# A change to a kernel

A Trainium2 kernel in raw Bass. Each change is traced through the code before it is run; then its result is given, and at the end why.

## The inputs

From the reference program:

~~~python
kernel_name = 'mk_conv_preact_d2_conv_nhwc1024_r4_466555'
~~~

The reference program's inputs, by name, type and shape:

~~~text
x: float32 [32, 16, 16, 256]
L0_conv_Wq: float32 [256, 256]
L0_conv_Wk: float32 [256, 256]
L0_conv_Wv: float32 [256, 256]
L0_conv_bv: float32 [256]
L0_conv_Wo: float32 [256, 256]
L0_conv_bo: float32 [256]
L0_conv_logit_scale: float32 [16, 1, 1]
L0_conv_cpb_w1: float32 [128, 2]
L0_conv_cpb_b1: float32 [128]
L0_conv_cpb_w2: float32 [16, 128]
L1_conv_Wq_lb: float32 [8, 16, 256]
L1_conv_Wk_lb: float32 [8, 16, 256]
L1_conv_Wv_lb: float32 [8, 16, 256]
L1_conv_Wq_la: float32 [8, 16, 256]
L1_conv_Wk_la: float32 [8, 16, 256]
L1_conv_Wv_la: float32 [8, 16, 256]
L1_conv_Wo: float32 [256, 256]
~~~

## The kernel

This version passes the check below. Parts that the changes do not touch are left out, as marked.

~~~python
import math
from contextlib import ExitStack
import numpy as np
import concourse.bass as bass
from concourse import mybir
F32 = mybir.dt.float32
BF16 = mybir.dt.bfloat16
I32 = mybir.dt.int32
ALU = mybir.AluOpType
ACT = mybir.ActivationFunctionType
AX_X = mybir.AxisListType.X
AX_XY = mybir.AxisListType.XY
P = 128
SIDE = 16
TOKENS = SIDE * SIDE
WIN = 8
WTOK = WIN * WIN
HALF = WTOK // 2
SHIFT = 4
CH = 256
CT = CH // P
HEADS = 16
DIM = CH // HEADS
# ... lines 24 to 26 left out
COL = 32
QUADS = P // COL
# ... lines 29 to 38 left out
class Image:
# ... lines 40 to 42 left out
    def plus(self, n):
        return Image(self.pair, self.offset + n)
    def exists(self):
        return not isinstance(self.pair, int) or self.pair * 2 + self.offset >= 0
    def among(self, images):
        return not isinstance(self.pair, int) or self.pair * 2 + self.offset < images
    def index(self, n=0):
        return self.pair * 2 + (self.offset + n)
    def count(self, per, n=None):
        return self.pair * (2 * per) + (self.offset * per + (per if n is None else n))
    def dmas(self, n):
        return self.pair * (16 * n) + 16 * n * (self.offset // 2 + 1)
def wait(eng, sem, value):
    if not (isinstance(value, int) and value <= 0):
        eng.wait_ge(sem, value)
def wait_alone(eng, sem, value):
    if not (isinstance(value, int) and value <= 0):
        eng.wait_ge(sem, value)
        if not isinstance(value, int):
            eng.nop(nofuse=True)
def pipeline(eng, images, stages, lags, once=(None, None)):
    low, high = lags
    first_pair = (2 - low + 1) // 2
    last_pair = (images - 1 - high - 1) // 2
    pairs = range(first_pair, last_pair + 1)
    def step(s):
        if s == once[0]:
            once[1]()
        for stage, lag, *past in stages:
            if 0 <= s + lag < images + len(past):
                stage(Image(0, s + lag))
    if len(pairs) < 2:
        for s in range(-high, images - low):
            step(s)
        return
    for s in range(-high, 2 * pairs[0]):
        step(s)
    with eng.Fori(pairs[0], pairs[-1] + 1) as pair:
        for k in range(2):
            for stage, lag, *_ in stages:
                stage(Image(pair, k + lag))
    for s in range(2 * pairs[-1] + 2, images - low):
        step(s)
# ... lines 86 to 92 left out
def relative_points():
# ... lines 94 to 97 left out
    return rel.astype(np.float32).reshape(2, 2, HALF, WTOK).transpose(0, 2, 1, 3).reshape(2, WTOK * WTOK)
def build_network(nc, xr, out, given):
    images = xr.shape[1]
    scratch = nc.dram_tensor("scratch_heads", [2, 2, TOKENS // DIM, DIM, HEADS * DIM], F32).ap()
    with ExitStack() as shared:
        def sb(name, shape, dt=F32, ctx=shared):
            return ctx.enter_context(nc.sbuf_tensor(name, shape, dt))
        X = sb("X", [P, images + 1, CT, TOKENS])
        stats2 = sb("stats2", [P, images, CT, 6])
        probs = [sb(f"probs{k}", [P, 6144]) for k in range(2)]
# ... lines 108 to 112 left out
        G = shared.enter_context(nc.psum_tensor("psG", [P, 2048], F32))
        E = shared.enter_context(nc.psum_tensor("psE", [P, 512], F32))
        with ExitStack() as ctx:
            layer0(nc, ctx, images, xr, given, X, stats2, probs, xh, stack, ident, gavg, A, G, E)
        with ExitStack() as ctx:
            layer1(nc, ctx, images, out, given, scratch, X, stats2, probs, xh, stack, ident, gavg, A, G, E)
def layer0(nc, ctx, images, xr, given, X, stats2, probs, xh, stack, ident, gavg, A, G, E):
    def sb(name, shape, dt=F32):
        return ctx.enter_context(nc.sbuf_tensor(name, shape, dt))
    def sem(name):
        return ctx.enter_context(nc.semaphore(name))
    weights = [p[:, 0:WINDOWS * HEADS * HALF] for p in probs]
    prob = [p.rearrange("p (r o w q) -> p r o w q", r=QUADS, o=CT, w=WINDOWS) for p in weights]
    sq = probs[0][:, 2048:3072].rearrange("p (t c) -> p t c", t=TT)
# ... lines 127 to 133 stand in the diff
    across = probs[1][:, 3584:3840].rearrange("p (r o q) -> p r o q", r=QUADS, o=CT)
    wqk = probs[1][:, 5120:6144].rearrange("p (c o) -> p c o", c=CT)
    hidden = [p[:, 0:WTOK * WTOK // 2] for p in probs]
    flat = [stack[k][:, :, :, :].rearrange("p z h t -> p (z h t)").bitcast(F32) for k in range(2)]
    qt = [flat[k][:, 0:512].rearrange("p (o t) -> p o t", o=CT) for k in range(2)]
# ... lines 139 to 148 left out
    ebias = sb("ebias", [P, QUADS, CT, WTOK])
# ... lines 150 to 158 left out
    cm = sb("cm", [P, TT, P])
    ct = sb("ct", [P, TOKENS], BF16)
    vw = [sb(f"vw{k}", [P, WINDOWS, TILE_HEADS, COL]) for k in range(2)]
    ot = sb("ot", [P, CT, TOKENS])
    rd = sb("rd", [P, WTOK])
# ... lines 164 to 185 stand in the diff
    QK_OPS = 3
    def win(w):
        return slice(w * WTOK, (w + 1) * WTOK)
    def own_rows(r):
        return slice(r * COL, (r + 1) * COL)
    c_net, c_in, p_hid, a_hid, p_tab, a_tab, d_tab, a_tab2, tab_in, z_in, p_bz, d_scale, a_scale, d_bz = (
        sem(n) for n in ("c_net", "c_in", "p_hid", "a_hid", "p_tab", "a_tab", "d_tab", "a_tab2", "tab_in", "z_in",
                         "p_bz", "d_scale", "a_scale", "d_bz"))
    region_in, made, p_cm, summed = (sem(n) for n in ("region_in", "made", "p_cm", "summed"))
    net = [(pt, given["points"]), (w1, given["cpb_w1"]), (b1, given["cpb_b1"]), (w2, given["cpb_w2"]),
# ... lines 196 to 202 stand in the diff
        def _(sp):
            for group, done in ((net, c_net), (others, c_in)):
                for dst, src in group:
                    sp.dma_start(dst if isinstance(dst, bass.AP) else dst[:], src).then_inc(done, 16)
            sp.wait_ge(z_in, 2)
            for r in range(QUADS):
                rows = slice(r * COL + SLOTS, r * COL + SLOTS + MASKS)
                sp.dma_start(region_keys[rows, :, :], given["aux"][0:MASKS, 1, 0:4, win(WINDOWS - 1)]).then_inc(region_in, 16)
                sp.dma_start(region_queries[rows, :], given["aux"][0:MASKS, 0, 0, :]).then_inc(region_in, 16)
            def load(i):
                wait_alone(sp, stats, i.plus(-2).count(4, 1))
# ... lines 214 to 220 stand in the diff
            for o in range(CT):
                for c in range(CT):
                    last = nc.tensor.matmul(E[:, o:o + 1], wo[:, c, o * P:(o + 1) * P], bv[:, c:c + 1],
                                            start=(c == 0), stop=(c == CT - 1))
            last.then_inc(p_bz, 1)
# ... lines 226 to 233 left out
            def prepare():
                for q in range(HALF):
                    part, at = divmod(q * P, WTOK * WTOK // 2)
# ... lines 237 to 239 left out
                pe.wait_ge(made, 1)
# ... lines 241 to 243 left out
                pe.wait_ge(made, MADE)
                pe.wait_ge(a_tab, 1)
            def scores(i):
                wait(pe, c_out, i.count(1))
                wait(pe, exp_done, i.plus(-1).count(2))
                if i.plus(3).among(images):
                    wait(pe, gn_chain, i.plus(3).count(3, 1))
                for o in range(CT):
                    for w in range(WINDOWS):
                        for e in range(2):
                            for r in range(QUADS):
                                at = r * 512 + o * TOKENS + w * WTOK
                                nc.tensor.matmul(G[e * WTOK:(e + 1) * WTOK, at:at + WTOK], km[i.k][own_rows(r), o, w, e, :],
                                                 qt[i.k][own_rows(r), o, win(w)], start=(o == 0 and w == 0), stop=False,
                                                 tile_position=(r * COL, e * WTOK), skip_group_check=True)
                for o in range(CT):
                    for e in range(2):
                        for r in range(QUADS):
# ... lines 262 to 265 left out
                            if o == CT - 1 and e == 1:
                                last.then_inc(s_ready, 1)
            def bounds(i):
# ... lines 269 to 272 left out
                for t in range(TT):
                    for o in range(CT):
                        for ww in range(2):
                            for r in range(QUADS):
                                at = r * 512 + t * TOKENS + o * P
                                nc.tensor.matmul(G[ww * WTOK:(ww + 1) * WTOK, at:at + P], qt[i.k][own_rows(r), o, win(2 * t + ww)],
                                                 km[i.k][own_rows(r), o, 2 * t + ww, :, :], start=(t == 0 and o == 0), stop=False,
                                                 tile_position=(r * COL, ww * WTOK), skip_group_check=True)
                for t in range(TT):
                    for ww in range(2):
                        for r in range(QUADS):
                            at = r * 512 + t * TOKENS
                            last = nc.tensor.matmul(G[ww * WTOK:(ww + 1) * WTOK, at:at + TOKENS],
                                                    region_queries[own_rows(r), win(2 * t + ww)], region_keys[own_rows(r), :, :],
                                                    start=False, stop=True, tile_position=(r * COL, ww * WTOK),
                                                    skip_group_check=True)
                            if t == TT - 1 and ww == 1:
                                last.then_inc(max_ready, 1)
            def project_v(i):
                wait(pe, o_out, i.plus(-2).count(1))
                for w in range(WINDOWS):
                    for c in range(CT):
                        for e in range(2):
                            last = nc.tensor.matmul(A[2][e * WTOK:(e + 1) * WTOK, w * P:(w + 1) * P], xh[i.k][:, c, win(w)],
                                                    wv[:, c, :].rearrange("p (n e d) -> p e n d", e=2, d=DIM)[:, e],
                                                    start=(c == 0), stop=(c == CT - 1), tile_position=(0, e * WTOK),
                                                    skip_group_check=True)
                            if w == WINDOWS - 1 and c == CT - 1:
                                last.then_inc(proj_v, 1)
            def output(i):
                wait(pe, o_done, i.count(1))
                for o in range(CT):
                    dst = E[:, o * TOKENS:(o + 1) * TOKENS].rearrange("p (t rr ww c) -> p t ww rr c", t=TT, rr=WIN, ww=2)
# ... lines 306 to 310 left out
                last.then_inc(z_ready, 1)
            def turn(i):
                wait(pe, qkn_done, i.count(2))
                for n in range(2):
                    for o in range(CT):
                        for t in range(TT):
                            last = nc.tensor.transpose(A[n][:, o * TOKENS + t * P:o * TOKENS + (t + 1) * P],
                                                       qkn[:, t, n * CH + o * P:n * CH + (o + 1) * P], ident[:, :])
                    last.then_inc(turned, 1)
# ... lines 320 to 325 stand in the diff
                                                start=(n == 0), stop=(n == 7), tile_position=(0, r * COL), skip_group_check=True)
                        if n == 7:
                            last.then_inc(sums_done, 1)
            def weigh(i):
                wait(pe, v_out, i.count(2))
                if i.plus(1).among(images):
                    wait(pe, v_out, i.plus(1).count(2))
                for o in range(CT):
                    for w in range(WINDOWS):
                        for r in range(QUADS):
                            at = o * TOKENS + w * WTOK
                            last = nc.tensor.matmul(A[2][own_rows(r), at:at + WTOK], vw[i.k][:, w, QUADS * o + r, :],
                                                    prob[i.k][:, r, o, w, :], start=True, stop=True,
                                                    tile_position=(0, r * COL), skip_group_check=True)
                            if o == CT - 1 and w == WINDOWS - 1:
                                last.then_inc(pv_done, 1)
            def project(i, t):
                if t == 0:
                    wait(pe, xh_done, i.count(4))
                wait(pe, qk_out, i.plus(-1).count(QK_OPS, 1 if t == 0 else QK_OPS))
                for c in range(CT):
                    last = nc.tensor.matmul(A[t][:], xh[i.k][:, c, t * P:(t + 1) * P], wqk[:, c, :],
                                            start=(c == 0), stop=(c == CT - 1))
                last.then_inc(proj_qk, 1)
            def turn_c(i):
# ... lines 351 to 353 left out
                last.then_inc(c_turned, 1)
            def groups(i):
                wait(pe, stats, i.count(4))
                if i.plus(-3).among(images):
                    wait(pe, max_done, i.plus(-3).count(2))
# ... lines 359 to 370 stand in the diff
            nc.scalar.activation(scale[:], scale[:], ACT.Exp).then_inc(a_scale, 1)
            for n in range(8):
                act.wait_ge(p_hid, n + 1)
                nc.scalar.activation(hidden[n // 4][:, 512 * (n % 4):512 * (n % 4) + 512], A[n % 3][:], ACT.Relu,
                                     bias=b1[:, 0:1]).then_inc(a_hid, 1)
            act.wait_ge(d_bz, 1)
            act.wait_ge(z_in, ZEROED)
            def finish_table():
                act.wait_ge(p_tab, 1)
                nc.scalar.activation(table, G[:, 0:512], ACT.Exp, scale=-1.0).then_inc(a_tab, 1)
                act.wait_ge(made, MADE)
                act.wait_ge(d_tab, 2)
                by_parity = table.rearrange("p (q o r e) -> p e r o q", q=HALF, o=CT, r=QUADS)
                for half in range(2):
                    rows = slice(half * WTOK, (half + 1) * WTOK)
                    for r in range(QUADS):
# ... lines 387 to 390 left out
                act.wait_ge(a_tab2, 4 * QUADS)
                for half in range(2):
                    rows, other = slice(half * WTOK, (half + 1) * WTOK), slice((1 - half) * WTOK, (2 - half) * WTOK)
                    act.dma_start(ebias[other, :, :, half * HALF:(half + 1) * HALF].rearrange("p r o q -> p (r o) q"),
                                  across[rows, :, :, :].rearrange("p r o q -> p (r o) q")).then_inc(tab_in, 16)
            def square(i, t):
                wait(act, proj_qk, i.count(2, t + 1))
                wait(act, sum_done, i.plus(-1).count(2, t + 1))
                nc.scalar.activation(sq[:, t, :], A[t][:], ACT.Square).then_inc(squared, 1)
            def copy_v(i):
                wait(act, proj_v, i.count(2))
                wait(act, pv_done, i.plus(-2).count(QUADS))
                for e in range(2):
                    rows = slice(e * WTOK, (e + 1) * WTOK)
                    nc.scalar.activation(vw[i.k][rows, :, :, e * DIM:(e + 1) * DIM].rearrange("p w n d -> p (w n) d"),
                                         A[2][rows, :].rearrange("p (n d) -> p n d", d=DIM),
                                         ACT.Copy).then_inc(v_out, 1)
            def exponent(i, part):
                if part == 0:
                    wait(act, s_ready, i.count(QUADS))
                    wait(act, pv_done, i.plus(-2).count(QUADS))
                nc.scalar.activation(weights[i.k][:, part * 1024:(part + 1) * 1024], G[:, part * 1024:(part + 1) * 1024],
                                     ACT.Exp).then_inc(exp_done, 1)
            def copy_z(i):
                wait(act, z_ready, i.count(1))
                wait(act, x1_done, i.plus(-1).count(4))
                for o in range(CT):
                    nc.scalar.activation(zb[:, o, :], E[:, o * TOKENS:(o + 1) * TOKENS], ACT.Identity,
                                         bias=bz[:, o:o + 1]).then_inc(z_out, 1)
            def copy_qk(i):
                wait(act, turned, i.count(2, 1))
                wait(act, s_ready, i.plus(-2).count(QUADS))
                nc.scalar.activation(qt[i.k][:, :, :].rearrange("p o t -> p (o t)"), A[0][:, :], ACT.Copy).then_inc(qk_out, 1)
                wait(act, turned, i.count(2))
                for e in range(2):
                    nc.scalar.activation(km[i.k][:, :, :, e, :].rearrange("p o w k -> p (o w) k"),
                                         A[1][:, :].rearrange("p (n k) -> p n k", k=WTOK), ACT.Copy,
                                         scale=own[:, e:e + 1]).then_inc(qk_out, 1)
            def copy_o(i):
                wait(act, pv_done, i.count(QUADS))
                wait(act, z_ready, i.plus(-1).count(1))
                nc.scalar.activation(ot[:, :, :].rearrange("p o t -> p (o t)"), A[2][:, :], ACT.Copy).then_inc(o_out, 1)
            def copy_c(i):
                wait(act, c_turned, i.count(1))
                wait(act, s_ready, i.plus(-1).count(QUADS))
                nc.scalar.activation(ct[:, :], G[:, 0:TOKENS], ACT.Copy, scale=-1.0).then_inc(c_out, 1)
            def normalize(i):
                wait(act, newton, i.count(NEWTON))
                wait(act, proj_v, i.plus(-2).count(2))
                for c in range(CT):
                    src = X[:, bass.ds(i.index(1), 1), c, :].rearrange("p i (t rr ww c) -> p (i t) rr ww c", t=TT, rr=WIN, ww=2)
                    dst = xh[i.k][:, c, :].rearrange("p (t ww rr c) -> p t rr ww c", t=TT, ww=2, rr=WIN)
                    for ww in range(2):
# ... lines 444 to 451 stand in the diff
            nc.vector.tensor_scalar(scale[:], scale[:], LOG100, None, ALU.min).then_inc(d_scale, 1)
            dve.wait_ge(p_bz, 1)
            nc.vector.tensor_tensor(bz[:], E[:, 0:CT], bo[:], ALU.add).then_inc(d_bz, 1)
            dve.wait_ge(z_in, ZEROED)
            dve.wait_ge(a_scale, 1)
            def prepare():
                dve.wait_ge(c_in, 16 * len(others))
                dve.wait_ge(region_in, 16 * REGIONS)
                nc.vector.tensor_scalar(aqf, region_queries[:, :], -1.0, None, ALU.mult).then_inc(made, 1)
                unit = ident[:, :]
                nc.vector.reduce_sum(own[:, :], unit.rearrange("p (r e d) -> p e r d", e=2, d=DIM), AX_XY).then_inc(summed, 1)
# ... lines 463 to 479 stand in the diff
                dve.wait_ge(made, MADE)
                dve.wait_ge(a_tab, 1)
                nc.vector.tensor_scalar(table, table, 1.0, None, ALU.add).then_inc(d_tab, 1)
# ... lines 483 to 501 stand in the diff
                    wait(dve, tab_in, 32)
                both = (weights[i.k][:, part * 1024:(part + 1) * 1024]
                        .rearrange("p (n w q) -> p n w q", w=WINDOWS, q=WTOK))
                bias = ebias[:, 2 * part:2 * part + 2, :, :].rearrange("p r o q -> p (r o) q")
                nc.vector.tensor_tensor(both, both, bias.unsqueeze(2).to_broadcast([P, 4, WINDOWS, WTOK]),
                                        ALU.mult).then_inc(biased, 1)
            def norms(i, t):
                wait(dve, newton, i.plus(0).count(NEWTON))
                wait(dve, squared, i.count(2, t + 1))
                nc.vector.reduce_sum(rs[:, 32 * t:32 * t + 32], sq[:, t, :].rearrange("p (h e) -> p h e", e=DIM),
                                     AX_X).then_inc(sum_done, 1)
            def variances(i):
                wait(dve, g_ready, i.count(1))
                wait(dve, newton, i.plus(-1).count(NEWTON))
                nc.vector.reduce_sum(gs[:, :, :], G[:, 512:512 + 4 * CT].rearrange("p (c h s) -> p c s h", h=2, s=2),
                                     AX_X).then_inc(gn_chain, 1)
                wait(dve, gn_chain, i.count(3, 1))
                nc.vector.scalar_tensor_tensor(out=gm[:, :], in0=gs[:, :, 0], scalar=1.0, in1=gs[:, :, 0],
                                               op0=ALU.mult, op1=ALU.mult).then_inc(gn_chain, 1)
# ... lines 521 to 523 left out
            def seeds(i):
                wait(dve, sum_done, i.plus(-1).count(2))
                if i.among(images):
# ... lines 527 to 535 left out
                nc.vector.tensor_scalar(rs_y[:, :].bitcast(I32), rs_bits[:, :], -1.0, RSQRT_SEED, ALU.mult,
                                        ALU.add).then_inc(rs_ready, 1)
            def roots(i):
                wait(dve, rs_ready, i.count(3))
                nc.vector.scalar_tensor_tensor(out=rs_t[:, :], in0=rs_y[:, :], scalar=-0.5, in1=rs_y[:, :],
                                               op0=ALU.mult, op1=ALU.mult).then_inc(newton, 1)
                wait(dve, newton, i.count(NEWTON, 1))
                nc.vector.scalar_tensor_tensor(out=rs_t[:, :], in0=rs_t[:, :], scalar=1.0, in1=rs[:, :],
                                               op0=ALU.mult, op1=ALU.mult).then_inc(newton, 1)
                wait(dve, newton, i.count(NEWTON, 2))
                nc.vector.scalar_tensor_tensor(out=rs_y[:, :], in0=rs_t[:, :], scalar=1.5, in1=rs_y[:, :],
                                               op0=ALU.add, op1=ALU.mult).then_inc(newton, 1)
                wait(dve, newton, i.count(NEWTON, 3))
                nc.vector.scalar_tensor_tensor(out=rs_t[:, :], in0=rs_y[:, :], scalar=CUBIC, in1=rs_y[:, :],
                                               op0=ALU.mult, op1=ALU.mult).then_inc(newton, 1)
                wait(dve, newton, i.count(NEWTON, 4))
                nc.vector.scalar_tensor_tensor(out=rs_t[:, :], in0=rs_t[:, :], scalar=1.0, in1=rs[:, :],
                                               op0=ALU.mult, op1=ALU.mult).then_inc(newton, 1)
                wait(dve, newton, i.count(NEWTON, 5))
                nc.vector.scalar_tensor_tensor(out=rs_t[:, :], in0=rs_t[:, :], scalar=-1.25 / CUBIC, in1=rs_t[:, :],
                                               op0=ALU.add, op1=ALU.mult).then_inc(newton, 1)
                wait(dve, newton, i.count(NEWTON, 6))
                nc.vector.scalar_tensor_tensor(out=rs_y[:, :], in0=rs_t[:, :], scalar=1.875, in1=rs_y[:, :],
                                               op0=ALU.add, op1=ALU.mult).then_inc(newton, 1)
                wait(dve, newton, i.count(NEWTON, 7))
                q_part = rs_y[:, 0:64].rearrange("p (t n h) -> p t n h", t=TT, n=2)[:, :, 0, :]
                nc.vector.tensor_tensor(q_part, q_part, scale[:, :].unsqueeze(1).to_broadcast([P, TT, HEADS]),
                                        ALU.mult).then_inc(newton, 1)
                nc.vector.scalar_tensor_tensor(out=shift[:, :], in0=gs[:, :, 0], scalar=-1.0, in1=rs_y[:, 64:66],
                                               op0=ALU.mult, op1=ALU.mult).then_inc(newton, 1)
            def take_max(i, t):
                wait(dve, max_ready, i.count(QUADS))
                if t == 0:
                    wait(dve, c_turned, i.plus(-1).count(1))
                banks = G[:, :].rearrange("p (r x) -> p r x", r=QUADS)[:, :, t * TOKENS:(t + 1) * TOKENS]
                nc.vector.reduce_max(cm[:, t, :].rearrange("p (r s) -> p r s", s=COL)[:, :, 0:SLOTS],
                                     banks.rearrange("p r (s k) -> p r s k", k=WTOK), AX_X).then_inc(max_done, 1)
            def unit_qk(i):
                wait(dve, newton, i.plus(1).count(NEWTON))
                wait(dve, turned, i.plus(-1).count(2))
                for t in range(TT):
                    nc.vector.tensor_tensor(qkn[:, t, :].rearrange("p (h e) -> p h e", e=DIM),
                                            A[t][:].rearrange("p (h e) -> p h e", e=DIM),
                                            rs_y[:, 32 * t:32 * t + 32].unsqueeze(2).to_broadcast([P, 32, DIM]),
                                            ALU.mult).then_inc(qkn_done, 1)
            def stats_next(i):
# ... lines 582 to 585 left out
            def stats_first(i):
                wait_alone(dve, x_in[i.k], i.dmas(1))
                wait_alone(dve, g_ready, i.plus(-2).count(1))
                for c in range(CT):
                    nc.vector.bn_stats(bn[i.k][:, c, :], X[:, bass.ds(i.index(1), 1), c, :]
                                       .rearrange("p i t -> p (i t)")).then_inc(stats, 1)
                half = bn[i.k][:, :, :].rearrange("p c (h s) -> p (c h) s", s=3)
                wait(dve, stats, i.count(4, 2))
                nc.vector.scalar_tensor_tensor(out=mm[:, :], in0=half[:, :, 1], scalar=1.0, in1=half[:, :, 1],
                                               op0=ALU.mult, op1=ALU.mult).then_inc(stats, 1)
# ... lines 596 to 604 stand in the diff
        def _(pool):
            nc.gpsimd.memset(region_keys[:], 0.0).then_inc(z_in, 1)
            nc.gpsimd.memset(region_queries[:], 0.0).then_inc(z_in, 1)
            for k in range(2):
                nc.gpsimd.memset(vw[k][:], 0.0).then_inc(z_in, 1)
            nc.gpsimd.memset(sel, 0.0).then_inc(z_in, 1)
# ... lines 611 to 621 left out
            pipeline(pool, images, [(residual, -1)], LAGS)
# ... lines 623 to 645 left out
def layer1(nc, ctx, images, out, given, scratch, X, stats2, probs, xh, stack, ident, gavg, A, G, E):
    def sb(name, shape, dt=F32):
        return ctx.enter_context(nc.sbuf_tensor(name, shape, dt))
    def sem(name):
        return ctx.enter_context(nc.semaphore(name))
# ... lines 651 to 659 left out
    raw = sb("raw", [P, CT, TOKENS])
    sums = sb("sums", [P, CT, TOKENS])
# ... lines 662 to 678 left out
    c_in, z_in, sum_in, g_ready, var, newton, made = (
        sem(n) for n in ("c_in1", "z_in1", "sum_in", "g_ready1", "var1", "newton1", "made1"))
    loads = [(wqk, given["wqk1"]), (wv, given["wv1"]), (wo, given["wo1"]), (identb, given["identb"]), (below, given["below"]),
             (above, given["above"])]
    with nc.Block() as block:
        @block.sync
        def _(sp):
            for dst, src in loads:
                sp.dma_start(dst[:], src).then_inc(c_in, 16)
            sp.wait_ge(c_in, 16 * len(loads))
        @block.vector
        def _(dve):
            half = stats2[:, :, :, :].rearrange("p i c (h s) -> p (i c h) s", s=3)
            nc.vector.tensor_tensor(mm, half[:, :, 1], half[:, :, 1], ALU.mult).then_inc(var, 1)
            dve.wait_ge(var, 1)
            nc.vector.scalar_tensor_tensor(out=half[:, :, 2], in0=half[:, :, 2], scalar=2.0 / TOKENS, in1=mm,
                                           op0=ALU.mult, op1=ALU.add).then_inc(sum_in, 1)
            parity = ident[:, :].rearrange("p (r e d) -> p e r d", e=2, d=DIM)
            slots = ident[:, :].rearrange("p (r e d) -> p d e r", e=2, d=DIM)
            nc.vector.reduce_sum(own[:, :], parity, AX_XY).then_inc(made, 1)
            nc.vector.reduce_sum(at_row[:, :], slots[:, 0], AX_X).then_inc(made, 1)
            dve.wait_ge(made, 2)
            nc.vector.tensor_scalar(own_q[:, :], own[:, :], DIM ** -0.5, None, ALU.mult).then_inc(made, 1)
            nc.vector.tensor_scalar(lift[:, :], own[:, :], -1.0, None, ALU.mult).then_inc(made, 1)
            dve.wait_ge(g_ready, 1)
            nc.vector.reduce_sum(gs[:, :, :], E[:, 0:4 * n_stat].rearrange("p (n h s) -> p n s h", h=2, s=2),
                                 AX_X).then_inc(var, 1)
            dve.wait_ge(var, 2)
            nc.vector.tensor_tensor(gm[:, :], gs[:, :, 0], gs[:, :, 0], ALU.mult).then_inc(var, 1)
# ... lines 708 to 711 left out
            nc.vector.tensor_scalar(rs_half[:, :], rs[:, :], -0.5, None, ALU.mult).then_inc(var, 1)
# ... lines 713 to 718 left out
            for step in range(3):
                nc.vector.tensor_tensor(rs_t[:, :], flat_y, flat_y, ALU.mult).then_inc(newton, 1)
                dve.wait_ge(newton, 3 * step + 1)
                nc.vector.tensor_tensor(rs_t[:, :], rs_t[:, :], rs_half[:, :], ALU.mult).then_inc(newton, 1)
                dve.wait_ge(newton, 3 * step + 2)
                nc.vector.scalar_tensor_tensor(out=flat_y, in0=rs_t[:, :], scalar=1.5, in1=flat_y,
                                               op0=ALU.add, op1=ALU.mult).then_inc(newton, 1)
                dve.wait_ge(newton, 3 * step + 3)
            nc.vector.scalar_tensor_tensor(out=shift[:, :, :].rearrange("p i c -> p (i c)"), in0=gs[:, :, 0],
                                           scalar=-1.0, in1=flat_y, op0=ALU.mult, op1=ALU.mult).then_inc(newton, 1)
            dve.wait_ge(newton, 10)
            dve.wait_ge(made, 4)
        @block.tensor
        def _(pe):
            pe.wait_ge(sum_in, 1)
            nc.tensor.matmul(E[:, 0:4 * n_stat], gavg[:, :],
                             stats2[:, :, :, :].rearrange("p i c (h s) -> p (i c h) s", s=3)[:, :, 1:3],
                             start=True, stop=True).then_inc(g_ready, 1)
        @block.gpsimd
        def _(pool):
# ... lines 739 to 742 left out
            for k in range(2):
                nc.gpsimd.memset(va[k][:, :, :, DIM:COL], 1.0).then_inc(z_in, 1)
            pool.wait_ge(z_in, 5)
    stored, loaded, y_out = ([sem(f"{n}{k}") for k in range(2)] for n in ("stored", "loaded", "y_out"))
    pv_done, proj_qk, qk_out, ot_out, c_turned, c_out = (
        [sem(f"l1_{n}{o}") for o in range(2)] for n in ("pv_done", "proj_qk", "qk_out", "ot_out", "c_turned", "c_out"))
    proj_v, max_ready, s_ready, z_ready = (sem("l1_" + n) for n in ("proj_v", "max_ready", "s_ready", "z_ready"))
    exp_done, f_out, v_out, xh_done = (sem("l1_" + n) for n in ("exp_done", "f_out", "v_out", "xh_done"))
    max_done, y_done, r_done, masked = (sem("l1_" + n) for n in ("max_done", "y_done", "r_done", "masked"))
# ... lines 752 to 757 left out
    LAGS = (-2, 2)
    def own_rows(r):
        return slice(r * COL, (r + 1) * COL)
    with nc.Block() as block:
        @block.sync
        def _(sp):
            def regroup(i):
                wait_alone(sp, ot_out[0], i.count(1))
                wait_alone(sp, ot_out[1], i.count(1))
                wait_alone(sp, loaded[i.k], i.plus(-2).dmas(2))
# ... lines 768 to 773 left out
            def fetch(i):
                wait_alone(sp, stored[i.k], i.dmas(STORES))
                wait_alone(sp, f_out, i.plus(-1).count(1))
# ... lines 777 to 779 left out
            def store(i):
                wait_alone(sp, y_done, i.count(1))
                wait_alone(sp, y_out[i.k], i.plus(-2).dmas(1))
# ... lines 783 to 786 left out
            for k in range(2):
                sp.wait_ge(y_out[k], 16 * ((images + 1 - k) // 2))
        @block.tensor
        def _(pe):
            def burst(j, b):
                i = j.plus(-1)
                weighs, bounds = i.exists(), j.among(images)
# ... lines 794 to 801 left out
                for o in b.tiles:
# ... lines 803 to 807 left out
                    for e in range(2):
                        for bank, r in enumerate(b.weigh_rows):
                            if weighs:
# ... lines 811 to 815 left out
                                if e == 1 and o == b.tiles[-1]:
                                    last.then_inc(s_ready, 1)
# ... lines 818 to 826 left out
            def mask_bounds(b):
                for bank in (2, 3):
                    for o in b.tiles:
                        at = bank * 512 + b.column(o, 0)
                        scores = G[:, at:at + 2 * b.size].rearrange("p (e k) -> p e k", e=2)
# ... lines 832 to 835 left out
                last.then_inc(max_ready, 1)
            def weigh(i, o):
                wait(pe, masked, i.count(4, 2 if o == 0 else 4))
                wait(pe, v_out, i.count(1))
                wait(pe, ot_out[o], i.plus(-1).count(1))
                if o == 0 and i.plus(1).among(images):
                    wait(pe, v_out, i.plus(1).count(1))
# ... lines 843 to 854 left out
                last.then_inc(pv_done[o], 1)
            def project_qk(i, o):
# ... lines 857 to 867 left out
                last.then_inc(proj_qk[o], 1)
            def project_v(i):
                wait(pe, xh_done, i.count(CT))
                wait(pe, v_out, i.plus(-1).count(1))
# ... lines 872 to 876 left out
                last.then_inc(proj_v, 1)
            def turn_c(i, o):
# ... lines 879 to 885 left out
                last.then_inc(c_turned[o], 1)
            def output(i):
# ... lines 888 to 895 left out
                last.then_inc(z_ready, 1)
# ... lines 897 to 905 left out
        def _(act):
            def exponent(i, b):
                wait(act, s_ready, i.count(2 * ALL, 2 * (b.at + 1)))
                if b is WHOLE_0:
                    wait(act, pv_done[0], i.plus(-2).count(1))
                if b is HALVES:
                    wait(act, pv_done[1], i.plus(-2).count(1))
                nc.scalar.activation(weights[i.k][:, b.weights_at:b.weights_at + 1024], G[:, 0:1024], ACT.Exp).then_inc(exp_done, 1)
            def copy_q(i):
                wait(act, proj_qk[0], i.count(1))
                wait(act, s_ready, i.plus(-2).count(2 * ALL, 2 * HALF_DONE))
# ... lines 917 to 925 left out
            def copy_outputs(i, o):
                wait(act, pv_done[o], i.count(1))
                wait(act, stored[1 - i.k], i.plus(-1).dmas(STORES))
# ... lines 929 to 931 left out
            def copy_v(i):
                wait(act, proj_v, i.count(1))
                wait(act, pv_done[1], i.plus(-2).count(1))
                nc.scalar.activation(va[i.k][:, :, :, 0:DIM].rearrange("p t h e -> p (t h) e"),
                                     A[2][:, :].rearrange("p (n e) -> p n e", e=DIM), ACT.Copy).then_inc(v_out, 1)
# ... lines 937 to 942 left out
        def _(dve):
            def take_max(i, b):
                wait(dve, max_ready, i.count(ALL, b.at + 1))
                if b is WHOLE_0:
                    wait(dve, c_turned[0], i.plus(-1).count(1))
                if b is HALVES:
                    wait(dve, c_turned[1], i.plus(-1).count(1))
                banks = G[:, 1024:2048].rearrange("p (r x) -> p r x", r=2)
                rows = slice(b.bound_rows[0], b.bound_rows[0] + 2)
                if b.whole:
                    slots = cm[:, b.tile, b.queries_of(b.tile), :].rearrange("p (r e d) -> p r e d", e=2, d=DIM)[:, rows, :, 0]
                    scores = banks.rearrange("p r (e k) -> p r e k", e=2)
                else:
                    slots = (cm[:, :, :, :].rearrange("p o t x -> p (o t) x")[:, 0::3, :]
                             .rearrange("p o (r e d) -> p r o e d", e=2, d=DIM)[:, rows, :, :, 0])
                    scores = banks.rearrange("p r (o e k) -> p r o e k", o=2, e=2)
                nc.vector.reduce_max(slots, scores, AX_X).then_inc(max_done, 1)
            def copy_q(i):
                wait(dve, proj_qk[1], i.count(1))
                wait(dve, s_ready, i.plus(-2).count(2 * ALL))
                nc.vector.tensor_tensor(qm[i.k][:, 1, :, :], A[1][:, 0:TOKENS].unsqueeze(1).to_broadcast([P, 2, TOKENS]),
                                        own_q[:, :].unsqueeze(2).to_broadcast([P, 2, TOKENS]), ALU.mult).then_inc(qk_out[1], 1)
            def fold_bound(i, o):
                wait(dve, c_turned[o], i.count(1))
                for e in range(2):
                    q = qm[i.k][:, o, e, :]
                    nc.vector.scalar_tensor_tensor(out=q, in0=(E if o else A[1])[:, 0:TOKENS], scalar=lift[:, 1 - e:2 - e], in1=q,
                                                   op0=ALU.mult, op1=ALU.add).then_inc(c_out[o], 1)
# ... lines 971 to 983 left out
            def normalize(i):
# ... lines 985 to 1011 left out
def lay_out(x, L0_conv_Wq, L0_conv_Wk, L0_conv_Wv, L0_conv_bv, L0_conv_Wo, L0_conv_bo, L0_conv_logit_scale,
# ... lines 1013 to 1020 left out
    images = x.shape[0]
    rolled = np.roll(np.asarray(x), (-SHIFT, -SHIFT), axis=(1, 2)).reshape(images, TOKENS, CH)
    wo = rows(L0_conv_Wo)
    by_head = np.asarray(L0_conv_Wo).T.reshape(QUADS, QUADS, DIM, CH)
# ... lines 1025 to 1050 left out
def kernel(**inputs):
# ... lines 1052 to 1054 left out
    images = inputs["x"].shape[0]
# ... lines 1056 to 1060 left out
    got = run_bass_kernel_spmd(nc, [arrays], core_ids=[0]).results[0]["out"]
    return np.ascontiguousarray(got.transpose(1, 2, 0)).reshape(images, SIDE, SIDE, CH)
~~~

## The check

Each version is built for the chip and then run in the instruction-level simulator with its race detector on. The run must end, and the outputs must be finite and agree with the reference within bounds. A version can fail by a data race, a semaphore race, a deadlock, NaN or inf, wrong values, a read of memory that it has not written, or a refusal by the build. The simulator fills memory that was never written with NaN and refuses most reads of bytes that still belong to an earlier tile. The race detector takes semaphore waits and drains, with what follows from them, as order. Queue order serves between TensorE's matmuls and transposes, except in the row-tile case below; on another engine it does not order a compute instruction's write after an earlier compute instruction's read, whatever the distance. It also counts as data races, when nothing orders them, two engines on one PSUM bank and 32-partition quadrant, reads included; two matmuls from different row tiles of one tiling mode into one bank and quadrant; and two Pool instructions in which different Q7 cores both read or both write the same 16 partitions, the cores being counted from each operand's start partition. A wait on an engine's compute instruction covers its earlier compute instructions. Most reads of SBUF or PSUM bytes last written under another tensor's name are refused, padding included.

## Change 1, to the kernel above

~~~diff
--- before.py
+++ after.py
@@ -127,7 +127,6 @@
     qkn = probs[0][:, 3072:4096].rearrange("p (t c) -> p t c", t=TT)
     rdx = probs[0][:, 4096:4608]
     sel = probs[0][:, 4608:4864].rearrange("p (n j) -> p n j", j=COL)
-    spread = probs[0][:, 4864:4992]
     aqf = probs[0][:, 4992:5248]
     zb = probs[1][:, 2048:2560].rearrange("p (c t) -> p c t", c=CT)
     wo = probs[1][:, 3072:3584].rearrange("p (c o) -> p c o", c=CT)
@@ -164,22 +163,22 @@
     own = sb("own0", [P, 2])
     half_of = sb("half_of", [P, 2])
     slot_of = sb("slot_of", [P, 4])
-    block_of = sb("block_of", [P, 8])
-    group_of = sb("group_of", [P, QUADS, 2])
+    inverses = nc.dram_tensor("inverses", [2, P, WTOK], F32).ap()
     region_keys = sb("region_keys", [P, 4, WTOK], BF16)
     region_queries = sb("region_queries", [P, TOKENS], BF16)
     pick = sb("pick0", [P, 4, WTOK], BF16)
     table = ot[:, :, :].rearrange("p o t -> p (o t)")
     x_in = [sem(f"x_in{k}") for k in range(2)]
-    pv_done, proj_qk, proj_v, max_ready, s_ready, z_ready, turned, c_turned, g_ready, spread_done = (
+    pv_done, proj_qk, proj_v, max_ready, s_ready, z_ready, turned, c_turned, g_ready = (
         sem(n) for n in ("pv_done", "proj_qk", "proj_v", "max_ready", "s_ready", "z_ready", "turned",
-                         "c_turned", "g_ready", "spread_done"))
+                         "c_turned", "g_ready"))
     squared, exp_done, z_out, qk_out, c_out, xh_done, v_out = (
         sem(n) for n in ("squared", "exp_done", "z_out", "qk_out", "c_out", "xh_done", "v_out"))
     r_done, o_done, sum_done, gn_chain, rs_ready, max_done, qkn_done, x1_done, stats = (
         sem(n) for n in ("r_done", "o_done", "sum_done", "gn_chain", "rs_ready", "max_done", "qkn_done",
                          "x1_done", "stats"))
-    newton, biased, rdx_done, sums_done, o_out = (sem(n) for n in ("newton", "biased", "rdx_done", "sums_done", "o_out"))
+    newton, biased, sums_done, o_out = (sem(n) for n in ("newton", "biased", "sums_done", "o_out"))
+    put, got = ([sem(f"{n}{k}") for k in range(2)] for n in ("put", "got"))
     LAGS = (-1, 6)
     NEWTON = 9
     CUBIC = math.sqrt(0.375)
@@ -196,7 +195,7 @@
            (scale, given["scale0"]), (bv, given["bv0"]), (bo, given["bo0"]), (wo, given["wo0"])]
     others = [(gavg, given["gavg"]), (wqk, given["wqk0"]), (ident, given["ident"]), (wv, given["wv0"])]
     REGIONS = 2 * QUADS
-    MADE = 12
+    MADE = 11
     TABLE_STEP = -2
     with nc.Block() as block:
         @block.sync
@@ -214,7 +213,16 @@
                 src = xr.rearrange("(c p) i t -> p c i t", p=P)[:, :, bass.ds(i.index(), 1), :]
                 sp.dma_start(X[:, bass.ds(i.index(1), 1), :, :].rearrange("p i c t -> p c (i t)"),
                              src.rearrange("p c i t -> p c (i t)")).then_inc(x_in[i.k], 16)
-            pipeline(sp, images, [(load, 6)], LAGS)
+            def put_inverses(i):
+                wait_alone(sp, r_done, i.count(1))
+                wait_alone(sp, got[i.k], i.plus(-2).dmas(1))
+                sp.dma_start(inverses[i.k], rd[:, :]).then_inc(put[i.k], 16)
+            def get_inverses(i):
+                wait_alone(sp, put[i.k], i.dmas(1))
+                wait_alone(sp, o_done, i.plus(-1).count(1))
+                by_head = inverses[i.k].rearrange("(g u n) q -> g u (n q)", u=2, n=8)[:, 0]
+                sp.dma_start(rdx, by_head.unsqueeze(1).to_broadcast([8, DIM, 512])).then_inc(got[i.k], 16)
+            pipeline(sp, images, [(load, 6), (put_inverses, 0), (get_inverses, 0)], LAGS)
         @block.tensor
         def _(pe):
             pe.wait_ge(c_net, 16 * len(net))
@@ -320,6 +328,7 @@
             def sums(i):
                 wait(pe, biased, i.count(2))
                 wait(pe, z_out, i.plus(-1).count(2))
+                wait(pe, r_done, i.plus(-1).count(1))
                 for n in range(8):
                     for r in range(QUADS):
                         last = nc.tensor.matmul(E[own_rows(r), 0:WTOK], sel[:, n, :], prob[i.k][:, r, n // WINDOWS, n % WINDOWS, :],
@@ -359,12 +368,8 @@
                 nc.tensor.matmul(G[:, 512:512 + 4 * CT], gavg[:, :],
                                  bn[i.k][:, :, :].rearrange("p c (h s) -> p (c h) s", s=3)[:, :, 1:3],
                                  start=True, stop=True).then_inc(g_ready, 1)
-            def spread_sums(i):
-                wait(pe, rdx_done, i.count(1))
-                nc.tensor.matmul(E[:, :], spread, rdx, start=True, stop=True).then_inc(spread_done, 1)
-            pipeline(pe, images, [(scores, 0), (project_v, 1), (output, -1), (bounds, 1), (turn, 2), (sums, 0), (weigh, 0),
-                                  (lambda i: project(i, 0), 3), (groups, 4), (lambda i: project(i, 1), 3), (turn_c, 1),
-                                  (spread_sums, 0)], LAGS, once=(TABLE_STEP, prepare))
+            pipeline(pe, images, [(scores, 0), (project_v, 1), (bounds, 1), (output, -1), (turn, 2), (weigh, 0), (sums, 0),
+                                  (lambda i: project(i, 0), 3), (groups, 4), (turn_c, 1), (lambda i: project(i, 1), 3)], LAGS, once=(TABLE_STEP, prepare))
         @block.scalar
         def _(act):
             act.wait_ge(d_scale, 1)
@@ -444,8 +449,8 @@
                         nc.scalar.activation(dst[:, :, :, ww, :], src[:, :, :, ww, :], ACT.Identity,
                                              bias=shift[:, c:c + 1], scale=rs_y[:, 64 + c:65 + c]).then_inc(xh_done, 1)
             pipeline(act, images, [(lambda i: exponent(i, 0), 0), (lambda i: exponent(i, 1), 0),
-                                   (copy_v, 1), (copy_z, -1), (normalize, 3), (copy_qk, 2),
-                                   (copy_o, 0), (lambda i: square(i, 0), 3), (lambda i: square(i, 1), 3), (copy_c, 1)], LAGS, once=(TABLE_STEP, finish_table))
+                                   (copy_v, 1), (normalize, 3), (copy_z, -1), (copy_qk, 2),
+                                   (copy_o, 0), (lambda i: square(i, 0), 3), (copy_c, 1), (lambda i: square(i, 1), 3)], LAGS, once=(TABLE_STEP, finish_table))
         @block.vector
         def _(dve):
             dve.wait_ge(c_net, 16 * len(net))
@@ -463,17 +468,11 @@
                 nc.vector.reduce_sum(half_of[:, :], unit.rearrange("p (e k) -> p e k", e=2), AX_X).then_inc(summed, 1)
                 nc.vector.reduce_sum(slot_of[:, :], unit.rearrange("p (r j) -> p j r", j=COL)[:, 0:SLOTS, :],
                                      AX_X).then_inc(summed, 1)
-                by_sum = unit.rearrange("p (r u e n) -> p u r e n", r=QUADS, u=2, e=2)[:, 0]
-                nc.vector.reduce_sum(block_of[:, :], by_sum.rearrange("p r e n -> p n r e"), AX_XY).then_inc(summed, 1)
-                nc.vector.reduce_sum(group_of[:, :, :], by_sum, AX_X).then_inc(summed, 1)
-                dve.wait_ge(summed, 5)
+                dve.wait_ge(summed, 3)
                 nc.vector.tensor_tensor(pick[:, :, :], region_keys[:, :, :], slot_of[:, :].unsqueeze(2).to_broadcast([P, SLOTS, WTOK]),
                                         ALU.add).then_inc(made, 1)
-                nc.vector.tensor_copy(spread.rearrange("p (g d) -> p g d", d=DIM),
-                                      group_of[:, :, :].rearrange("p r e -> p (r e)").unsqueeze(2)
-                                      .to_broadcast([P, 8, DIM])).then_inc(made, 1)
                 for n in range(8):
-                    nc.vector.tensor_copy(sel[:, n, :].rearrange("p (u e n) -> p u e n", u=2, e=2)[:, :, :, n],
+                    nc.vector.tensor_copy(sel[:, n, :].rearrange("p (e u n) -> p u e n", u=2, e=2)[:, :, :, n],
                                           half_of[:, :].unsqueeze(1).to_broadcast([P, 2, 2])).then_inc(made, 1)
                 dve.wait_ge(p_cm, 1)
                 nc.vector.tensor_copy(cm[:, :, :].rearrange("p t s -> p (t s)"), G[:, 512:768]).then_inc(made, 1)
@@ -483,19 +482,14 @@
                 dve.wait_ge(d_tab, 1)
                 nc.vector.reciprocal(table, table).then_inc(d_tab, 1)
             def outputs(i):
-                wait(dve, spread_done, i.count(1))
+                wait_alone(dve, got[i.k], i.dmas(1))
                 wait(dve, o_out, i.count(1))
                 raw = ot[:, :, :].rearrange("p o t -> p (o t)")
-                nc.vector.tensor_tensor(raw, E[:, :], raw, ALU.mult).then_inc(o_done, 1)
+                nc.vector.tensor_tensor(raw, rdx, raw, ALU.mult).then_inc(o_done, 1)
             def invert_sums(i):
                 wait(dve, sums_done, i.count(QUADS))
-                wait(dve, rdx_done, i.plus(-1).count(1))
+                wait_alone(dve, put[1 - i.k], i.plus(-1).dmas(1))
                 nc.vector.reciprocal(rd[:, :], E[:, 0:WTOK]).then_inc(r_done, 1)
-            def spread_blocks(i):
-                wait(dve, r_done, i.count(1))
-                wait(dve, spread_done, i.plus(-1).count(1))
-                nc.vector.tensor_tensor(rdx.rearrange("p (n q) -> p n q", q=WTOK), rd[:, :].unsqueeze(1).to_broadcast([P, 8, WTOK]),
-                                        block_of[:, :].unsqueeze(2).to_broadcast([P, 8, WTOK]), ALU.mult).then_inc(rdx_done, 1)
             def add_bias(i, part):
                 wait(dve, exp_done, i.count(2, part + 1))
                 if part == 0:
@@ -596,9 +590,9 @@
                 wait(dve, stats, i.count(4, 3))
                 nc.vector.scalar_tensor_tensor(out=half[:, :, 2], in0=half[:, :, 2], scalar=2.0 / TOKENS, in1=mm[:, :],
                                                op0=ALU.mult, op1=ALU.add).then_inc(stats, 1)
-            pipeline(dve, images, [(lambda i: add_bias(i, 0), 0), (unit_qk, 2), (lambda i: add_bias(i, 1), 0), (lambda i: take_max(i, 0), 1), (lambda i: take_max(i, 1), 1),
-                                   (invert_sums, 0), (spread_blocks, 0), (stats_next, -1), (stats_first, 5),
-                                   (variances, 4), (lambda i: norms(i, 0), 3), (lambda i: norms(i, 1), 3), (outputs, 0),
+            pipeline(dve, images, [(outputs, -1), (lambda i: add_bias(i, 0), 0), (unit_qk, 2), (lambda i: add_bias(i, 1), 0), (lambda i: take_max(i, 0), 1), (lambda i: take_max(i, 1), 1),
+                                   (invert_sums, 0), (stats_first, 5), (stats_next, -1),
+                                   (variances, 4), (lambda i: norms(i, 0), 3), (lambda i: norms(i, 1), 3),
                                    (seeds, 4, 1), (roots, 4, 1)], LAGS,
                      once=(TABLE_STEP, prepare))
         @block.gpsimd
~~~

### Trace

1. Hunks, in the diff's order.
- `spread` goes (probs[0] columns 4864 to 4992).
- `block_of` and `group_of` go; DRAM tensor `inverses` [2, 128, 64] arrives.
- `spread_done` and `rdx_done` go; `put[2]` and `got[2]` arrive.
- `MADE` changes from 12 to 11.
- SP gains `put_inverses` (rd to DRAM) and `get_inverses` (DRAM to rdx, each row repeated 16 times).
- `sums` gains a wait on `r_done` of the previous image.
- `spread_sums` goes. The TensorE stage list changes: bounds before output, weigh before sums, turn_c before the second project.
- ScalarE order changes: normalize before copy_z, copy_c before the second square.
- VectorE prepare loses two reductions and one copy; the `sel` row order becomes (e u n).
- `outputs` reads rdx in place of E; `invert_sums` waits on `put`; `spread_blocks` goes.
- VectorE stage list: outputs moves to lag -1 and comes first; stats_first precedes stats_next.

2. Constants. `made` is now incremented by aqf (1), pick (1), sel (8) and cm (1), which is 11 and equals `MADE`. `summed` is incremented by own, half_of and slot_of, which is 3 and equals the wait. Both agree.

3. Do the values survive the DRAM route? Each `sel[:, n, :]` gets ones at column e*16 + u*8 + n for both u, from `half_of[:, e]`. Row r*32 + e*16 + u*8 + n of E[:, 0:64] therefore holds the sum for quad r, parity e, block n, where n = o*4 + w.
`by_head` splits the partition as (g u n) with g = 2r + e and takes u = 0, which gives [8, 512] in (n q). Broadcasting 16 times puts it on partitions g*16 + d, so rdx row 32r + 16e + d, column n*64 + q, holds the matching inverse. `ot` has the same row and column layout (o, w, q).
The element counts are 8*16*512 = 128*512. Whether the DMA builder takes a [8, 16, 512] source for a [128, 512] target is not stated in the Trainium skill. A repeated source is allowed there, since only repeated destinations are warned against.

4. DMA semaphores. For `Image(0, i)`, `dmas(1)` is 16*(i//2 + 1). With i = 0: put waits r_done >= 1; the `got` wait has value 0 and is skipped; put[0] reaches 16; get waits put[0] >= 16 and then raises got[0] to 16. With i = 2: put waits got[0] >= 16, so DRAM slot 0 has been read before it is rewritten, and put[0] goes to 32. Only one DMA is in flight per semaphore, since put(i) follows got(i-2) and get(i) follows put(i). The full count of 16 per DMA is what the Trainium skill (DMA: Bandwidth & Descriptors) requires before data counts as landed.

5. rd and rdx reuse. `invert_sums(i)` overwrites rd after `put[1 - i.k]` for image i-1, so the earlier DMA has finished reading. `get_inverses(i)` overwrites rdx after `o_done` of i-1, so `outputs(i-1)` has finished reading. Both hazards are ordered.

6. Bank E. Users per image are sums (write), reciprocal (read), output (write) and copy_z (read). `output(i)` waits `o_done(i)`, which VectorE raises after `invert_sums(i)`, so the reciprocal's read is covered. `sums(i+1)` waits `z_out` of i for copy_z's read, and `r_done` of i for the reciprocal's. The bank is free each time.

7. Could the new order lock up? At step s, VectorE opens with `outputs(s-1)`, needing got(s-1), which depends on r_done(s-1) from step s-1. SP reaches `get(s)` after o_done(s-1), raised at the start of VectorE's step s. `sums(s)` needs biased(s), z_out(s-1) and r_done(s-1), none of which needs `sums(s)`. weigh(s) needs v_out(s+1), which ScalarE raises after exponent(s), with proj_v(s+1) issued earlier on TensorE. No cycle appears in the printed waits.

8. weigh before sums. `weigh` reads `prob[i.k][:, r, o, w, :]` for r = 0..3. Those bytes are `weights[i.k]`, columns 512r to 512r + 511. VectorE rewrites them in place: `nc.vector.tensor_tensor(both, both, bias...)` with `.then_inc(biased, 1)`, part 0 covering columns 0 to 1023 (r = 0, 1) and part 1 covering 1024 to 2047 (r = 2, 3).
The only printed TensorE wait on that semaphore is `wait(pe, biased, i.count(2))`, inside `sums`. Before the change, sums(i) stood ahead of weigh(i) and its wait served both. Now weigh(i) is issued first, with its own waits only on `v_out`. Is the bias write covered by something else?

9. Candidate covers, middle trip. `v_out` comes from ScalarE `copy_v`, which waits proj_v and pv_done of i-2; neither follows add_bias(i). `turn(s+2)` waits `qkn_done` of s+2, which VectorE raises in `unit_qk(s+2)`. That stage stands after add_bias(s, 0) and before add_bias(s, 1), so it covers part 0 only. `output(s-1)` waits o_done(s-1), from `outputs`, now VectorE's first stage in the step and thus ahead of both bias parts. The head of `bounds` is left out, so a cover from it in a middle trip cannot be excluded by the printed lines.

10. Last trip settles that. Take s = images - 1. project_v(s+1), bounds(s+1) and turn(s+2) fail `0 <= s + lag < images + len(past)` and are not issued. TensorE issues scores(s), output(s-1), weigh(s). scores waits c_out(s), exp_done(s-1); output waits o_done(s-1); weigh waits v_out(s) only, because `i.plus(1).among(images)` is false. copy_v(s) ran on ScalarE one step earlier, ahead of exponent(s).
For this image, then, nothing orders weigh(s) after add_bias(s, 0) or add_bias(s, 1), nor even after exponent(s), which writes the same columns. exponent(s) does wait s_ready(s), but weigh waits for nothing that follows it. The reads of prob are unordered with the ScalarE and VectorE writes.

11. The other direction. exponent(i) overwrites weights[i.k] after pv_done(i-2), which no longer covers sums(i-2). It also waits s_ready(i), raised by later TensorE matmuls in scores(i), so that reuse stays ordered.

12. Weighing. The DRAM round trip, bank E and the counts hold. The moved `weigh` has lost its order after the softmax writes, certainly for the last image, and, by the printed waits, its order after the bias write of part 1 for the others. The race detector should report an SBUF race on `probs`, between TensorE's weigh read and VectorE's add_bias or ScalarE's exponent write. Wrong values could follow from the same fault, but the race comes first. The smaller risk is a build refusal over the broadcast DMA's shape.

Verdict before the run: it fails with a data race (chance of passing: 4 in 100).

### Result

The version failed with a data race.

~~~text
RaceCondition: Single-core race (core 0)
READ(probs0) without proper synchronization with prior op WRITE(probs0) which is DVE instruction #114, but this READ is only synchronized with DVE instructions through #113.
Prior Instruction I-4117 : DVE TensorTensor wait:S[exp_done]>=2 out=[dt.float32@probs0_set+1024:[[6144, 128], [1, 1024]]] in=[dt.float32@probs0_set+1024:[[6144, 128], [1, 1024]], dt.float32@ebias_set+256:[[512, 128], [64, 4], [0, 4], [1, 64]]] op=AluOpType.mult  update:S[biased]++1
Current Instruction I-560 :  PE Matmult out=[dt.float32@psA2_set+32768:[[512, 32], [1, 64]]] in=[dt.float32@probs0_set+1024:[[6144, 128], [1, 64]], dt.float32@vw0_set+64:[[1024, 128], [1, 32]]] start_tensor_calc=True stop_tensor_calc=True tile_size=(128, 32) tile_position=(0, 64) 
~~~

## Trying a fix

Steps 8 to 10 found this. DVE #114 is `add_bias` part 1 of image 0 (`exp_done` >= 2); PE I-560 is `weigh`'s r = 2 read at `probs0` offset 1024. Cover through #113 matches `qkn_done` from `unit_qk`. `weigh` needs its own `biased` wait.

~~~diff
--- before.py
+++ after.py
@@ -337,4 +337,5 @@
                             last.then_inc(sums_done, 1)
             def weigh(i):
+                wait(pe, biased, i.count(2))
                 wait(pe, v_out, i.count(2))
                 if i.plus(1).among(images):
~~~

Two counts of `biased` cover both in-place multiplications, and through `exp_done` the exponents, in the last trip too. VectorE reaches both parts of `add_bias` without needing `weigh` or `sums` of the same image, so the new wait closes no cycle. The main risk is a second fault that the early stop hid: the DRAM round trip or the reordered stages whose heads are left out. The printed counts and bank E handovers look sound. Chance of passing: 85 in 100.

The patched version passed the check.

The pass confirms that `biased`, awaited in `weigh`, removes the race, and that no second fault shows in the simulator; the patched version was not run on a chip. The patch cures the fault and keeps all of change 1. `weigh` cannot start before both bias parts, as its reads need. The same wait left in `sums` is now redundant and could go. The pass does not test each reordered stage alone.

## Why change 1 failed

The rule that decides the case is the check's: order between two engines comes from semaphore waits and drains, so an SBUF read on TensorE needs a wait that covers VectorE's write. Before the change, `wait(pe, biased, i.count(2))` in `sums` stood ahead of `weigh` in the TensorE queue and protected both readers.

A chip is exposed too: the Trainium skill's architecture page calls unsynced concurrent access to the same memory a real hazard, and `weigh` could multiply weights still lacking their bias.

The trace in hindsight. The trace's forecast was right. Step 8 decided it, by finding that the only printed `biased` wait had fallen behind `weigh`. Step 9 also predicted the split: `qkn_done` "covers part 0 only", and the first pair reported is part 1, for image 0.

Step 9 left open the unseen head of `bounds`; the message shows that it gives part 1 of image 0 no cover. Step 12 is incomplete: for image images - 2, `turn(s+2)` is not issued either, so part 0 loses that printed cover as well. Step 3's doubt about the broadcast DMA's shape is settled for the build and the simulator, as the patched version keeps those lines and passes.

To carry over. When a stage list for one engine is reordered, list the waits each moved stage had relied on from stages formerly ahead of it, and check each buffer it reads or writes, part by part, against its own waits and those of the stages still ahead of it.
